# Graph layer: nearest-neighbour search, adjacency products, weighted gather and normalized output

A Trainium2 kernel in raw Bass, and a series of changes to it. Each change is traced through the code, then its result is given.

The main part walks `G` = 8 groups of `GT` = 8 row tiles: PE computes scores from `zst`, `zh` and `zl`, ACT copies them to `score`, and DVE and Pool search and gather neighbours. Beside this, each group but the last streams `NP` = 36 adjacency pieces: SP loads them into the four `raw` buffers inside `ring`, ACT or Pool rounds each into `ah`, and Pool writes the low part into `al`, which lies on the same bytes as `raw`. PE sums `xgh` and `xgl` times `ah`, and `xgh` times `al`, in two PSUM banks; ACT copies a finished block to `flush` and Pool's DMA writes it to `acc_dram` for group 0 and adds it there for the later groups. In group 6 every fourth piece is plain: PE multiplies `x_plain` by `raw` directly. Explicit semaphores (`ld_b`, `rounded`, `rounded_pool`, `rest`, `ah_read`, `prodb`) order the engines.

## The inputs

The reference program's inputs, by name, type and shape:

~~~text
x: float32 [8192, 128]
adj: float32 [8192, 8192]
L0_gnn_W1: float32 [128, 128]
L0_gnn_b1: float32 [128]
L0_gnn_W2: float32 [128, 128]
L0_gnn_b2: float32 [128]
~~~

## The kernel

This version passes the check below. Parts that the changes do not touch are left out, as marked.

~~~python
import itertools
import numpy as np
import concourse.bass as bass
from concourse import mybir
from contextlib import ExitStack
F32 = mybir.dt.float32
F32R = mybir.dt.float32r
U32 = mybir.dt.uint32
ALU = mybir.AluOpType
ACT = mybir.ActivationFunctionType
AX = mybir.AxisListType.X
N, D, P = 8192, 128, 128
T = N // P
BC = 512
B = N // BC
TB = BC // P
KNN, TOP = 4, 8
GT = 8
G = T // GT
HB = 9
EC = 2 * BC
NE = N // EC
SQH = B // 2
SLOTS_A, SLOTS_B = 14, 4
SLOTS_2, SLOTS_X = 6, 2
SLOTS_END = (0, 1, 2, 3, SLOTS_2, SLOTS_2 + B // TB)
SLOTS_Y = {16: 2 * B // 4, 17: 3 * B // 4}
X_FROM = {14: 2 * B // 4, 15: 3 * B // 4}
STREAM_END = 12
ORDER_2 = (0, B - 1, B - 2) + tuple(range(1, B - 2))
YB = 7
SUMS_EARLY = 2
STEP_2 = 3
LOW_AT = 10
ROW_BANKS = (2, 0, 3)
DEFER = (0, 1, 2, 3, 4, 4, 4, 3, 1, 0, 0, 0, 0, 0, 0, 0)
AHEAD = 3
RAW_T = 6
BY_POOL = 2
RESTS = 2
LIGHTS, HEAVIES = range(HB), range(HB, B)
LAST = (G - 1) * GT // TB
FIN = (0, 1, 9, 2, 10, 3, 11, 4, 5, 12, 6, 7, 13, 8, 14, 15)
FIN_AT = (24, 30, 36, 42, 49, 56, 62, 69, 75, 82, 89, 96, 103, 110, 116, 129)
OPEN_T, SUM_AFTER, ACC_AT = 6, 4, (9, 20, 40)
SLOT = TB * BC
PT = 2
PIECE = PT * BC
PIECES = GT // PT
RAW, SPLIT, BANKS = 4, 3, 2
FIRST_LOADS, PREP_BACK, PREP_ON = 3, 2, 1
SEEDED = (3, 4, 5, 6, 7, 2)
PLAIN_TILES = 2
ON_POOL = tuple(k for k in range(HB * (GT // 2)) if k % 3 == 2 or 31 <= k)
LN_EPS, D2_EPS, SLOPE = 1e-5, 1e-10, 0.1
C_ID, C_WIN = 0, P
WIN = P + 2 * (SQH - 1)
C_E = C_WIN + WIN
C_MASK = C_E + SQH * P
C_ALL = C_MASK + 2
# ... lines 61 to 69 left out
def held(b):
    return range(b - DEFER[b], b)
# ... lines 72 to 103 left out
def build(nc, x, at, W1, b1, W2, b2, consts, out, xs_dram, xh_dram, xl_dram, acc_dram):
# ... lines 105 to 112 left out
    def left(n):
        b, q = one[n]
        if (b, q) not in prod_at:
            return n + 2
        return n + 3 if q < b else B * (q + 1) + AHEAD + 4
# ... lines 118 to 120 left out
    def next_slot(n, may):
        def free_at(k):
            if now[k] is None:
                return -1
            if n >= n_one and now[k] < n_one and k in X_FROM:
                return n_one + SLOTS_B + 1
            return left(now[k]) if now[k] < n_one else now[k] + 3
        return min((free_at(k), k) for k in may)[1]
    for n in range(n_one + len(two)):
        if n < n_one - STREAM_END:
            k = next_slot(n, [*range(SLOTS_A), *(k for k, b in SLOTS_Y.items() if left(n) <= B * (b + 1)),
                              *(k for k, b in X_FROM.items() if left(n) <= B * b)])
        elif n < n_one:
            k = next_slot(n, SLOTS_END)
        else:
# ... lines 136 to 145 left out
    with ctx:
        top_of = {"next": -(-nc.sbuf_base // 64) * 64}
        def sb(name, shape, dt=F32, at=None):
            if at is None:
                at = top_of["next"]
                top_of["next"] += -(-int(np.prod(shape[1:])) * 4 // 64) * 64
            top_of[name] = at
            return nc.alloc_sbuf_tensor_at(name, shape, dt, offset=at)
        def sem(name):
            return ctx.enter_context(nc.semaphore(name))
        R1 = sb("R1", [P, 2 * N])
        R2 = sb("R2", [P, N])
        ring = sb("ring", [P, SLOTS_B, TB, BC])
        zh = sb("zh", [P, N], F32R)
        zl = sb("zl", [P, N], F32R)
        sqn = sb("sqn", [P, 2, BC], F32R)
        sel = sb("sel", [P, SQH, P], F32R)
        zst = sb("zst", [P, 2, 2, P], F32R)
        ident = sb("ident", [P, P])
        w1 = sb("w1", [P, D])
        b1r = sb("b1r", [P, D])
        w2 = sb("w2", [P, D])
        b2r = sb("b2r", [P, D])
        masks = sb("masks", [P, 2])
        ones = sb("ones", [P, 1])
        rowsum = sb("rowsum", [P, T])
        dsc = sb("dsc", [P, T])
        sq = sb("sq", [P, T])
        d2s = sb("d2s", [P, T])
        sval_t = sb("sval_t", [P, T * KNN])
        tiny = sb("tiny", [P, 5, GT])
        xs = R1[:, 0:N].rearrange("p (t d) -> p t d", d=D)
        cache = sb("cache", [P, SLOTS_A - SLOTS_2, TB, BC], at=top_of["zh"])
        slots_a = [ring[:, k] for k in range(SLOTS_B)]
        slots_a += [R1[:, N + k * SLOT:N + (k + 1) * SLOT].rearrange("p (k c) -> p k c", c=BC) for k in range(2)]
        slots_a += [cache[:, k] for k in range(SLOTS_A - SLOTS_2)]
        slots_a += [R1[:, k * SLOT:(k + 1) * SLOT].rearrange("p (k c) -> p k c", c=BC) for k in (2, 3)]
        slots_a += [R2[:, b * BC:b * BC + SLOT].rearrange("p (k c) -> p k c", c=BC) for b in SLOTS_Y.values()]
        total = R1[:, N + 2 * SLOT:N + 3 * SLOT]
        tmp = R1[:, 2 * N - SLOT:2 * N]
        half = tmp[:, 0:2 * BC]
        part = tmp[:, 3 * BC:4 * BC]
        e_raw = tmp[:, 0:SQH * P]
        y = tmp[:, 0:BC]
        zn = tmp[:, BC:2 * BC].rearrange("p (j d) -> p j d", j=TB)
        window = tmp[:, 2 * BC:2 * BC + WIN]
        junk = tmp[:, 2 * BC + 256:2 * BC + 256 + P]
        z2 = tmp[:, 3 * BC:4 * BC]
        score = [R1[:, 0:N], R1[:, N:2 * N]]
        raw = [ring[:, :].rearrange("p s k c -> p (s k c)")[:, i * PIECE:(i + 1) * PIECE]
               .rearrange("p (k c) -> p k c", k=PT) for i in range(RAW)]
        over = top_of["ring"] + RAW * PIECE * 4
        ah = sb("ah", [P, SPLIT, PT, BC], F32R, at=over)
        al = sb("al", [P, RAW, PT, BC], F32R, at=top_of["ring"])
        passed = sb("passed", [P, 4])
        x_plain = sb("x_plain", [P, PT, D], at=top_of["w1"])
        assert top_of["b1r"] == top_of["w1"] + D * 4
        xgh = sb("xgh", [P, GT, D], F32R, at=over + SPLIT * PIECE * 4)
        assert over + SPLIT * PIECE * 4 + GT * D * 4 <= top_of["ring"] + SLOTS_B * SLOT * 4
        acc = R2[:, 0:HB * BC]
        sq_row = {c: R2[:, i * EC:(i + 1) * EC].rearrange("p (b c) -> p b c", b=2) for i, c in enumerate(SEEDED[:-1])}
        over_sq = sb("over_sq", [P, 2, 2, BC], at=top_of["sqn"])
        sq_row[SEEDED[-1]] = over_sq[:, :, 1]
        at_ = [max(HB * BC, (len(SEEDED) - 1) * EC)]
        def cut(n):
            at_[0] += n
            return R2[:, at_[0] - n:at_[0]]
        xg = cut(GT * D).rearrange("p (j d) -> p j d", j=GT)
        flush = cut(BC)
        top = cut(GT * TOP).rearrange("p (j m) -> p j m", j=GT)
        place = cut(GT * TOP).bitcast(U32).rearrange("p (j m) -> p j m", j=GT)
        pairs = cut(GT * 2).rearrange("p (j m) -> p j m", j=GT)
# ... lines 218 to 220 left out
        sidx = cut(T * KNN).bitcast(U32).rearrange("p (t m) -> p t m", t=T)
        assert at_[0] + GT * D <= N
        xgl = sb("xgl", [P, GT, D], F32R, at=top_of["R2"] + 4 * at_[0])
        xsh = sb("xsh", [P, T, D], F32R, at=top_of["zh"])
        xsl = sb("xsl", [P, T, D], F32R, at=top_of["zl"])
        over1 = top_of["R1"] + 4 * N
        ah_2 = [sb(f"ah_2{k}", [P, TB, BC], F32R, at=over1 + k * SLOT * 4) for k in range(2)]
        al_2 = [sb(f"al_2{k}", [P, TB, BC], F32R, at=top_of["R1"] + k * SLOT * 4) for k in range(2)]
        x_last = sb("x_last", [P, 2, 2, TB, D], F32R, at=over1 + 2 * SLOT * 4)
        def half_of_xs(part, q):
            if q >= B - 2:
                return x_last[:, q - (B - 2), part]
            return (xsh, xsl)[part][:, q * TB:(q + 1) * TB]
        spare = R2[:, (B - 1) * BC:B * BC]
        raw_t = [R1[:, k * SLOT:(k + 1) * SLOT].rearrange("p (k c) -> p k c", c=BC) for k in range(3)]
        for name, where in (("raw_sq", top_of["sqn"]), ("raw_z", top_of["zl"] + 3 * SLOT * 4),
                            ("raw_ring", top_of["ring"] + 3 * SLOT * 4)):
            raw_t.append(sb(name, [P, TB, BC], at=where)[:, :, :])
        def low_tile(t):
            return xsl[:, t] if t < (G - 2) * GT else xsh[:, t + GT]
# ... lines 241 to 244 left out
        def cut1(n):
            bt[0] += n
            return R1[:, bt[0] - n:bt[0]]
# ... lines 248 to 254 left out
        def cut2(n):
            ct[0] += n
            return small[:, ct[0] - n:ct[0]]
# ... lines 258 to 261 left out
        PS = ctx.enter_context(nc.psum_tensor("PS", [P, 8, BC], F32))
# ... lines 263 to 308 left out
        seeded = sem("seeded")
        ah_read = sem("ah_read")
        rounded_pool = sem("rounded_pool")
        s_acc = sem("s_acc")
        s_acc_in = [sem(f"s_acc_in{k}") for k in range(len(ACC_AT))]
        ld_b = [sem(f"ld_b{s}") for s in range(RAW)]
        prodb = sem("prodb")
        flushed = sem("flushed")
        s_split = sem("s_split")
        s_xs = [sem(f"s_xs{k}") for k in range(G - 1)]
        ld_t = [sem(f"ld_t{k}") for k in range(RAW_T)]
        rounded = sem("rounded")
        rest = sem("rest")
        idx_ok = sem("idx_ok")
        xgh_ok = sem("xgh_ok")
        xg_first = sem("xg_first")
        x_plain_ok = sem("x_plain_ok")
        d2_ok = sem("d2_ok")
        pool3 = sem("pool3")
        taken = sem("taken")
        recip_ok = sem("recip_ok")
        xg_scaled = sem("xg_scaled")
        rnd_t = sem("rnd_t")
        al_pool = sem("al_pool")
        al_dve = sem("al_dve")
        prod_t = sem("prod_t")
        light_ok = sem("light_ok")
        s_gx = [[sem(f"s_gx{k}_{j}") for j in range(TB)] for k in range(2)]
        wt_ok = sem("wt_ok")
        gs_ok = sem("gs_ok")
        u_ok = sem("u_ok")
        yf_light = sem("yf_light")
# ... lines 341 to 349 left out
        class Link:
            def __init__(self, eng, own, base):
                self.eng, self.own, self.base, self.n = eng, own, base, 0
            def __call__(self, ins):
                self.n += 1
                ins.then_inc(self.own, 1)
                self.eng.wait_ge(self.own, self.base + self.n)
        def hold(eng):
            eng.sem_inc(gate, 1)
        def bcast(ap, n):
            return ap.unsqueeze(len(ap.shape)).to_broadcast(list(ap.shape) + [n])
        def refine(link, eng, r, y0, a, y1):
            link(eng.tensor_tensor(a, y0, y0, ALU.mult))
            link(eng.tensor_tensor(a, a, r, ALU.mult))
            hold(eng)
            link(eng.tensor_scalar(a, a, -0.5, 1.5, ALU.mult, ALU.add))
            link(eng.tensor_tensor(y1, y0, a, ALU.mult))
        def newton(link, r, root, y0, a, y1):
            link(nc.vector.reciprocal(y0, root))
            refine(link, nc.vector, r, y0, a, y1)
# ... lines 370 to 380 left out
        def free_of_stage_1(eng, k):
            m = last_in[k]
            eng.wait_ge(rows_added, (B - 1) * (m // B) + max(m % B, 1))
            if one[m] in prod_at:
                eng.wait_ge(prod1, prod_at[one[m]])
        for n, (b, q) in enumerate(two):
            last_quad[b] = n + 1
        CHAIN = 9
        def is_seeded(first, j, c):
            return c in SEEDED and not (first and j < PLAIN_TILES)
        def pair(first, j, c):
            k = c % 2 if first and j == 0 else c % 3
            return PS[:, (0, 2, 6)[k]:(0, 2, 6)[k] + 2]
        def rounds(k):
            return sum(i in ON_POOL for i in range(k))
        def wait_rounded(eng, g, k):
            if k in ON_POOL:
                eng.wait_ge(rounded_pool, rounds(NP) * g + rounds(k) + 1)
            else:
                eng.wait_ge(rounded, (NP - rounds(NP)) * g + k - rounds(k) + 1)
        def is_first(n):
            return isinstance(n, int) and n == 0
# ... lines 403 to 407 left out
        def wait_rest(eng, u, part_=RESTS - 1):
            if place_of[u] < BY_POOL:
                eng.wait_ge(al_pool, place_of[u] + 1)
            else:
                eng.wait_ge(al_dve, RESTS * (place_of[u] - BY_POOL) + part_ + 1)
        def wait_halves_free(eng, u):
            if place_of[u] >= 2:
                eng.wait_ge(prod_t, halved[place_of[u] - 2] + 1)
        def wait_yf(eng, f):
            if FIN[f] in LIGHTS:
                eng.wait_ge(yf_light, n_light[f])
            else:
                eng.wait_ge(yf_heavy, n_heavy[f])
        NP, LATE, LATE_IN, GAP = HB * PIECES, 10, 18, 5
        early, late = NP - LATE, LATE
        turn = [[[] for _ in range(NE)] for _ in range(GT)]
        for k in range(late):
            at_k = (2 * k + 1) * LATE_IN // (2 * late)
            turn[at_k // NE][at_k % NE].append((2, early + k))
        for k in range(early):
            at_k = 2 * NE + GAP + ((k + 1) * ((GT - 2) * NE - GAP) - 1) // early
            turn[at_k // NE][at_k % NE].append((1, k))
        turn_last = [[[bk for bk in cell if bk[0] == 2] for cell in row] for row in turn]
        for k in range(NP):
            at_k = 2 * NE + GAP + ((k + 1) * ((GT - 2) * NE - GAP) - 1) // NP
            turn_last[at_k // NE][at_k % NE].append((1, k))
        def is_last(g):
            return isinstance(g, int) and g == G - 1
        def pieces_at(g, j, c):
            table = turn_last if isinstance(g, int) and g == G - 1 else turn
            return [(back, k) for back, k in table[j][c] if not isinstance(g, int) or g >= back]
        def is_plain(g, k):
            return isinstance(g, int) and g == G - 2 and k % PIECES == 0
        def prepared(at):
            cells = [[[] for _ in range(NE)] for _ in range(GT)]
            for k in range(NP):
                u = at[k - PREP_BACK] + PREP_ON if k >= PREP_BACK else at[NP + k - PREP_BACK] + PREP_ON - GT * NE
                back = 1 + u // (GT * NE)
                cells[u // NE % GT][u % NE].append((back, k))
            return cells
        at_late = {early + k: GT * NE + (2 * k + 1) * LATE_IN // (2 * late) for k in range(late)}
        at_of = {**{k: 2 * NE + GAP + ((k + 1) * ((GT - 2) * NE - GAP) - 1) // early for k in range(early)}, **at_late}
        at_last = {k: 2 * NE + GAP + ((k + 1) * ((GT - 2) * NE - GAP) - 1) // NP for k in range(NP)}
        prep = prepared(at_of)
        prep_last = [[[bk for bk in cell if bk[0] == 2] for cell in row] for row in prep]
        for k in range(NP):
            u = at_last[k - PREP_BACK] + PREP_ON if k >= PREP_BACK else at_late[NP + k - PREP_BACK] + PREP_ON - GT * NE
            u = min(u, GT * NE - 1)
            prep_last[u // NE][u % NE].append((1, k))
        def prepared_at(g, j, c):
            table = prep_last if isinstance(g, int) and g == G - 1 else prep
            return [(back, k) for back, k in table[j][c] if not isinstance(g, int) or g >= back]
        @block.sync
        def _(sp):
# ... lines 462 to 464 left out
            sp.dma_start(masks[:, :], consts[:, C_MASK:C_MASK + 2]).then_inc(s_const, 16)
            sp.dma_start(w1[:, :], W1).then_inc(s_const, 16)
            sp.dma_start(w2[:, :], W2).then_inc(s_const, 16)
            sp.dma_start(b1r[:, :], b1.partition_broadcast(P)).then_inc(s_const, 16)
            sp.dma_start(b2r[:, :], b2.partition_broadcast(P)).then_inc(s_const, 16)
            for n, (b, q) in enumerate(one + two):
# ... lines 471 to 476 left out
                elif m is not None:
                    sp.wait_ge(rows_added, (B - 1) * (m // B) + max(m % B, 1))
                    if one[m] in prod_at:
                        sp.wait_ge(prod1, prod_at[one[m]])
                sp.dma_start(slots_a[slot_of[n]], at[b, q]).then_inc(ld_a[slot_of[n]], 16)
                if n < n_one and n % B == B // 2:
                    for k, b_from in X_FROM.items():
# ... lines 484 to 488 left out
            sp.wait_ge(y_ok, B)
            sp.dma_start(xg, x[:, 0:GT]).then_inc(s_xn, 16)
            def group_loads(g, first):
                for k in range(NP):
                    ib, p = k // PIECES, k % PIECES
                    if not first or k >= RAW:
                        sp.wait_ge(prodb, g * NP + (k - RAW + 1))
                    half = p % (TB // PT) * PT
                    src = at[ib, bass.ds(g * (GT // TB) + p // (TB // PT), 1), :, half:half + PT, :]
                    sp.dma_start(raw[k % RAW], src.rearrange("o p k c -> p (o k) c")).then_inc(ld_b[k % RAW], 16)
                    if k == FIRST_LOADS - 1:
                        sp.wait_ge(xg_ok, g + 1)
                        dst = xs_dram[bass.ds(g * GT * P, GT * P)]
                        sp.dma_start(dst.rearrange("(t p) d -> p t d", p=P), xg).then_inc(s_xg, 16)
                        dst = xh_dram[bass.ds(g, 1)].rearrange("o p t d -> p (o t) d")
                        sp.dma_start(dst, xgh[:, :, :].bitcast(F32)).then_inc(s_split, 16)
                        dst = xl_dram[bass.ds(g, 1)].rearrange("o p t d -> p (o t) d")
                        sp.dma_start(dst, xgl[:, :, :].bitcast(F32)).then_inc(s_split, 16)
                        sp.wait_ge(s_xg, 16 * (g + 1))
                        sp.dma_start(xg, x[:, bass.ds((g + 1) * GT, GT)]).then_inc(s_xn, 16)
            group_loads(0, True)
            with sp.Fori(1, G - 1) as g:
                group_loads(g, False)
            def load_t(u):
                b, h = tail[u]
                if u >= RAW_T and plain[u - RAW_T]:
                    sp.wait_ge(prod_t, u - RAW_T + 1)
                elif u >= RAW_T:
                    wait_rest(sp, u - RAW_T)
                sp.dma_start(raw_t[u % RAW_T], at[b, h]).then_inc(ld_t[u % RAW_T], 16)
            def load_xs(g):
                low = g if g < G - 2 else G - 1
                sp.dma_start(xsh[:, g * GT:(g + 1) * GT].bitcast(F32), xh_dram[g]).then_inc(s_xs[g], 16)
                dst = (xsl if g < G - 2 else xsh)[:, low * GT:(low + 1) * GT].bitcast(F32)
                sp.dma_start(dst, xl_dram[g]).then_inc(s_xs[g], 16)
# ... lines 524 to 533 left out
            load_t(4)
            sp.wait_ge(prodb, NP * (G - 1))
            load_t(5)
            for u in range(RAW_T, len(tail)):
# ... lines 538 to 549 left out
        def _(pe):
# ... lines 551 to 564 left out
            def row_sums(b):
                pe.wait_ge(part_ok, b + 1)
                if b >= 1:
                    pe.wait_ge(sums_read, b)
                for j in range(TB):
                    i = pe.matmul(PS[:, YB, j:j + 1], part[:, j * P:(j + 1) * P], ones[:, :], start=True, stop=True)
                i.then_inc(summed, 1)
# ... lines 572 to 597 left out
            def squares(pi):
                b = blocks2[pi]
                k = b % SQH
                pe.wait_ge(z2_ok, pi + 1)
                pe.matmul(PS[:, 6 + b // SQH], window[:, 2 * (SQH - 1 - k):2 * (SQH - 1 - k) + P], z2,
                          start=b in (0, B - 1), stop=b in (SQH - 1, B - 3)).then_inc(sqs, 1)
# ... lines 604 to 631 left out
            def scores(g, j, c, first):
# ... lines 633 to 641 left out
                if on_seed:
                    pe.wait_ge(seeded, len(SEEDED) * (GT * g + j - PLAIN_TILES) + c - SEEDED[-1] + 1)
                elif not (first and j == 0):
                    pe.wait_ge(copied, NE * (GT * g + j) + (c - 2 if c >= 3 else (-1, 0, -2)[c]))
                elif c >= 2:
                    pe.wait_ge(copied, c - 1)
                for h in range(2):
                    cc = 2 * c + h
                    bank = pair(first, j, c)[:, h]
                    cols = slice(cc * BC, (cc + 1) * BC)
                    pe.matmul(bank, zst[:, par, 0], zh[:, cols], start=not on_seed, stop=False, skip_group_check=True)
                    pe.matmul(bank, zst[:, par, 0], zl[:, cols], start=False, stop=False, skip_group_check=True)
                    i = pe.matmul(bank, zst[:, par, 1], zh[:, cols], start=False, stop=on_seed, skip_group_check=True)
                if not on_seed:
                    if first and j == 0 and c % (NE // 2) == 0:
                        pe.wait_ge(sqn_ok, 1 + c // (NE // 2))
                    for h in range(2):
                        cc = 2 * c + h
                        i = pe.matmul(pair(first, j, c)[:, h], sel[:, cc % SQH], sqn[:, cc // SQH], start=False,
                                      stop=True, skip_group_check=True)
                i.then_inc(gram, 1)
            def squares_row(i):
                c = SEEDED[i]
                before = [k for k in range(i) if SEEDED[k] % 3 == c % 3]
                if before:
                    pe.wait_ge(sq_row_ok, before[-1] + 1)
                else:
                    pe.wait_ge(copied, PLAIN_TILES * NE)
                for h in range(2):
                    cc = 2 * c + h
                    m = pe.matmul(pair(False, 0, c)[:, h], sel[:, cc % SQH], sqn[:, cc // SQH], start=True, stop=True)
                m.then_inc(sq_rows, 1)
            def piece(g, k):
                if k and not is_plain(g, k - 1):
                    second_half(g, k - 1)
                ib, p, s = k // PIECES, k % PIECES, k % SPLIT
                bank = PS[:, 4 + ib % BANKS]
                if p == 0:
                    if not (isinstance(g, int) and g == 0 and ib < BANKS):
                        pe.wait_ge(flushed, HB * g + max(ib - BANKS + 1, 0))
                if is_plain(g, k):
                    pe.wait_ge(x_plain_ok, 1)
                    pe.wait_ge(ld_b[k % RAW], 16 * ((NP // RAW) * g + k // RAW + 1))
                    for kk in range(PT):
                        i = pe.matmul(bank, x_plain[:, kk], raw[k % RAW][:, kk], start=kk == 0, stop=False)
                        i.then_inc((ah_read, prodb)[kk], 1)
                    return
                if ib == 0 and p < 2:
                    pe.wait_ge((xg_first, xg_ok)[p], g + 1)
                wait_rounded(pe, g, k)
                for kk in range(PT):
                    t = p * PT + kk
                    pe.matmul(bank, xgh[:, t], ah[:, s, kk], start=p == 0 and kk == 0, stop=False)
                    i = pe.matmul(bank, xgl[:, t], ah[:, s, kk], start=False, stop=False)
                i.then_inc(ah_read, 1)
                if k == NP - 1:
                    second_half(g, k)
            def second_half(g, k):
                ib, p = k // PIECES, k % PIECES
                pe.wait_ge(rest, NP * g + k + 1)
                for kk in range(PT):
                    i = pe.matmul(PS[:, 4 + ib % BANKS], xgh[:, p * PT + kk], al[:, k % RAW, kk], start=False,
                                  stop=p == PIECES - 1 and kk == PT - 1)
                i.then_inc(prodb, 1)
            def group_pe(g):
                for j in range(GT):
# ... lines 708 to 787 left out
        def _(act):
            saved = 0
            def high_half(q):
                act.wait_ge(xs_ok, q + 1)
                if q < B - 2:
                    free_of_stage_1(act, SLOTS_2 + q // TB)
                else:
                    act.wait_ge(part_ok, B)
                act.activation(half_of_xs(0, q), xs[:, q * TB:(q + 1) * TB], ACT.Copy).then_inc(xh_ok, 1)
            def round_2(n):
                act.wait_ge(ld_a[slot_of[n_one + n]], turn_of[n_one + n])
                if n < 2:
                    free_of_stage_1(act, SLOTS_B + n)
                else:
                    act.wait_ge(prod2, n - 1)
                act.activation(ah_2[n % 2][:, :, :], slots_a[slot_of[n_one + n]], ACT.Copy).then_inc(rnd_2, 1)
            for b in range(B):
                if b == B - 1:
# ... lines 806 to 832 left out
            def z_split(pi):
                b = blocks2[pi]
                act.wait_ge(zt, pi + 1)
                act.activation(zh[:, b * BC:(b + 1) * BC], PS[:, 5], ACT.Copy)
                if pi >= 1:
                    act.wait_ge(sqs, pi)
                act.activation(z2, PS[:, 5], ACT.Square).then_inc(z2_ok, 1)
# ... lines 840 to 849 left out
            def s_of_distances(g):
                act.wait_ge(dist_ok, g + 1)
                act.activation(dist, dist, ACT.Sqrt).then_inc(act3, 1)
                act.wait_ge(act3, g + 1)
                act.activation(near, dist, ACT.Exp, scale=-0.5).then_inc(near_ok, 1)
            def root_of_sums(g):
                act.wait_ge(r2_ok, g + 1)
                act.activation(tiny[:, 1], tiny[:, 0], ACT.Sqrt).then_inc(root2_ok, 1)
            def round_piece(g, k):
                turns = (NP // RAW) * g + k // RAW + 1
                n = NP * g + k
                act.wait_ge(ld_b[k % RAW], 16 * turns)
                if not (isinstance(g, int) and n < SPLIT):
                    act.wait_ge(ah_read, n - SPLIT + 1)
                    act.wait_ge(rest, n - SPLIT + 1)
                act.activation(ah[:, k % SPLIT], raw[k % RAW], ACT.Copy).then_inc(rounded, 1)
            def flush_unit(g, ib):
                act.wait_ge(prodb, PIECES * (HB * g + ib + 1))
                if not (isinstance(g, int) and g == 0 and ib == 0):
                    act.wait_ge(s_acc, 16 * (HB * g + ib))
                act.activation(flush, PS[:, 4 + ib % BANKS], ACT.Copy).then_inc(flushed, 1)
            def copy_squares(i):
                act.wait_ge(y_ok, B)
                act.wait_ge(sq_rows, i + 1)
                act.activation(sq_row[SEEDED[i]], pair(False, 0, SEEDED[i]), ACT.Copy).then_inc(sq_row_ok, 1)
            def seed(c):
                act.activation(pair(False, 0, c), sq_row[c], ACT.Copy).then_inc(seeded, 1)
            def group_act(g):
                first = isinstance(g, int) and g == 0
                for j in range(GT):
                    for c in range(NE):
# ... lines 881 to 888 left out
                        act.activation(score[j % 2][:, c * EC:(c + 1) * EC].rearrange("p (b c) -> p b c", b=2),
                                       pair(first, j, c), ACT.Copy).then_inc(copied, 1)
                        if first and (j, c) == (PLAIN_TILES - 1, NE - 1):
                            for i in range(len(SEEDED)):
# ... lines 893 to 897 left out
                            z_squares(B - 1)
                        if first and (j, c) == (0, 1):
                            z_split(B - 1)
                        if not first and (j, c) == (1, 3):
                            s_of_distances(g - 1)
                        if not first and (j, c) == (1, 6):
                            root_of_sums(g - 1)
                        if c + 3 in SEEDED and not (first and j < PLAIN_TILES):
                            act.wait_ge(copied, NE * (GT * g + j) + c + 1)
                            seed(c + 3)
                        last = is_last(g) and j == GT - 1
                        if c == SEEDED[-1] + 3 and not (first and j < PLAIN_TILES) and not last:
                            act.wait_ge(copied, NE * (GT * g + j) + c + 1)
                            seed(SEEDED[-1])
                        for back, k in prepared_at(g, j, c):
                            if k not in ON_POOL and is_plain(g - back, k):
                                act.activation(passed[:, 0:1], ones[:, :], ACT.Copy).then_inc(rounded, 1)
                            elif k not in ON_POOL:
                                round_piece(g - back, k)
                        if (j, c) == (2, 3) and not (isinstance(g, int) and g < 2):
                            flush_unit(g - 2, HB - 1)
                        for back, k in pieces_at(g, j, c):
                            if k and k % PIECES == 0:
                                flush_unit(g - back, k // PIECES - 1)
            group_act(0)
            for g in (1, 2):
                group_act(g)
            with act.Fori(3, G - 1) as g:
                group_act(g)
            group_act(G - 1)
            flush_unit(G - 2, HB - 1)
            act.wait_ge(prodb, NP * (G - 1))
            def round_t(u):
                act.wait_ge(ld_t[u % RAW_T], 16 * (u // RAW_T + 1))
                wait_halves_free(act, u)
                act.activation(ah_t[place_of[u] % 2][:, :, :], raw_t[u % RAW_T], ACT.Copy).then_inc(rnd_t, 1)
            def load_xb(f):
                if f >= 2:
                    act.wait_ge(out_ok, f - 1)
                act.dma_start(xb[f % 2], x[:, FIN[f] * TB:(FIN[f] + 1) * TB]).then_inc(s_xb[f % 2], 16)
            def weigh(f, j):
                act.wait_ge(s_gx[f % 2][j], 16 * KNN * (f // 2 + 1))
                t = FIN[f] * TB + j
                for m in range(KNN):
                    i = act.activation(gx[f % 2][:, j, m], gx[f % 2][:, j, m], ACT.Copy, scale=sval[:, t, m:m + 1])
                i.then_inc(wt_ok, 1)
            def heavy_y(f):
                act.wait_ge(u_ok, f + 1)
                if f >= 2:
                    act.wait_ge(v_ok, f - 1)
                act.activation(yf[f % 2], PS[:, (FIN[f] - HB) % 2], ACT.Copy).then_inc(yf_heavy, 1)
            def root_var(f):
                act.wait_ge(var_ok, f + 1)
                act.activation(rstd[f % 2], mv[f % 2][:, :, 1], ACT.Sqrt).then_inc(std_ok, 1)
# ... lines 952 to 959 left out
            def store(f):
                act.wait_ge(out_ok, f + 1)
                act.dma_start(out[:, FIN[f] * TB:(FIN[f] + 1) * TB], res[f % 2]).then_inc(s_out[f % 2], 16)
# ... lines 963 to 989 left out
        def _(pool):
            def stationary(g, j, first):
                if not (first and j < 2):
                    pool.wait_ge(gram, NE * (GT * g + j - 1))
                    hold(pool)
                t = (GT * g + j) * P
                pool.tensor_copy(zst[:, j % 2, 0], zh[:, bass.ds(t, P)]).then_inc(st_ok, 1)
                pool.tensor_copy(zst[:, j % 2, 1], zl[:, bass.ds(t, P)]).then_inc(st_ok, 1)
            def add_unit(g, ib):
                pool.wait_ge(flushed, HB * g + ib + 1)
                hold(pool)
                if is_first(g):
                    pool.dma_start(acc_dram[ib], flush).then_inc(s_acc, 16)
                else:
                    pool.dma_start(acc_dram[ib], flush, accum_op=ALU.add).then_inc(s_acc, 16)
            def rest_of_piece(g, k):
                n = NP * g + k
                if k in ON_POOL:
                    pool.wait_ge(ld_b[k % RAW], 16 * ((NP // RAW) * g + k // RAW + 1))
                    hold(pool)
                    if not (isinstance(g, int) and n < SPLIT):
                        pool.wait_ge(ah_read, n - SPLIT + 1)
                        hold(pool)
                        pool.wait_ge(rest, n - SPLIT + 1)
                        hold(pool)
                    pool.tensor_copy(ah[:, k % SPLIT], raw[k % RAW]).then_inc(rounded_pool, 1)
                wait_rounded(pool, g, k)
                pool.tensor_tensor(al[:, k % RAW], raw[k % RAW], ah[:, k % SPLIT].bitcast(F32), ALU.subtract)\
                    .then_inc(rest, 1)
            def take_first(g):
                if not is_first(g):
# ... lines 1021 to 1060 left out
            def scale_xg(g):
                pool.wait_ge(s_xn, 16 * (g + 1))
                hold(pool)
                pool.wait_ge(d2_ok, g + 1)
                hold(pool)
                pool.tensor_tensor(xg, xg, bcast(tiny[:, 4], D), ALU.mult).then_inc(xg_scaled, 1)
            def high_of_xg(g):
                if not is_first(g):
                    pool.wait_ge(prodb, NP * g)
                    hold(pool)
                    pool.wait_ge(s_split, 32 * g)
                    hold(pool)
                pool.wait_ge(xg_scaled, g + 1)
                hold(pool)
                pool.tensor_copy(xgh[:, 0:PT], xg[:, 0:PT]).then_inc(xgh_ok, 1)
                pool.wait_ge(xgh_ok, 2 * g + 1)
                hold(pool)
                pool.tensor_tensor(xgl[:, 0:PT], xg[:, 0:PT], xgh[:, 0:PT].bitcast(F32), ALU.subtract)\
                    .then_inc(xg_first, 1)
                pool.tensor_copy(xgh[:, PT:GT], xg[:, PT:GT]).then_inc(xgh_ok, 1)
            def low_of_xg(g):
                pool.wait_ge(xgh_ok, 2 * g + 2)
                hold(pool)
                pool.tensor_tensor(xgl[:, PT:GT], xg[:, PT:GT], xgh[:, PT:GT].bitcast(F32), ALU.subtract)\
                    .then_inc(xg_ok, 1)
            def group_pool(g):
                first = isinstance(g, int) and g == 0
                for j in range(GT):
                    if j < GT - 1:
                        stationary(g, j + 1, first)
                    elif not (isinstance(g, int) and g == G - 1):
                        stationary(g + 1, 0, False)
                    for c in range(NE):
                        if not first and (j, c) == (1, 1):
                            take_others(g - 1)
                        if not first and (j, c) == (1, 4):
                            near_sums(g - 1)
                        if not first and (j, c) == (2, 0):
                            scale_of_rows(g - 1)
                        if (j, c) == (3, 0) and not is_last(g):
                            take_first(g)
                        if not first and (j, c) == (2, 0):
                            scale_xg(g - 1)
                        if not first and (j, c) == (2, 2):
                            high_of_xg(g - 1)
                        if is_last(g) and (j, c) == (2, 2):
                            pool.tensor_copy(x_plain[:, :, :], xg[:, 0:PT]).then_inc(x_plain_ok, 1)
                        if not first and (j, c) == (2, 2):
                            low_of_xg(g - 1)
                        if (j, c) == (2, 3) and not (isinstance(g, int) and g < 2):
                            add_unit(g - 2, HB - 1)
                        for back, k in prepared_at(g, j, c):
                            if is_plain(g - back, k):
                                if k in ON_POOL:
                                    pool.tensor_copy(passed[:, 1:2], ones[:, :]).then_inc(rounded_pool, 1)
                                pool.tensor_copy(passed[:, 2:3], ones[:, :]).then_inc(rest, 1)
                            else:
                                rest_of_piece(g - back, k)
                        for back, k in pieces_at(g, j, c):
                            if k and k % PIECES == 0:
                                add_unit(g - back, k // PIECES - 1)
            pool.wait_ge(z2_ok, 2 + GT // TB)
            pool.wait_ge(zl_ok, 2 + GT // TB)
            stationary(0, 0, True)
            group_pool(0)
            for g in (1, 2):
                group_pool(g)
            with pool.Fori(3, G - 1) as g:
                group_pool(g)
            group_pool(G - 1)
            add_unit(G - 2, HB - 1)
            for u in range(BY_POOL):
                pool.wait_ge(rnd_t, u + 1)
# ... lines 1134 to 1136 left out
            dst = xs_dram[(G - 1) * GT * P:G * GT * P]
            pool.dma_start(dst.rearrange("(t p) d -> p t d", p=P), xg).then_inc(s_xg_last, 16)
            pool.wait_ge(idx_ok, G)
            pool.wait_ge(s_xg, 16 * (G - 1))
# ... lines 1141 to 1151 left out
        def _(v):
            link = Link(v, dve, 0)
            v.memset(ones[:, :], 1.0).then_inc(dve, 1)
            link.n += 1
            v.wait_ge(s_const, 16 * 8)
# ... lines 1157 to 1168 left out
            def add_tiles(b):
                v.wait_ge(rows_added, (B - 1) * (b + 1))
                link(v.tensor_tensor(half, total[:, 0:2 * BC], total[:, 2 * BC:4 * BC], ALU.add))
                v.tensor_tensor(part, half[:, 0:BC], half[:, BC:2 * BC], ALU.add).then_inc(part_ok, 1)
            def read_sums(b):
                v.wait_ge(summed, b + 1)
                v.tensor_copy(rowsum[:, b * TB:(b + 1) * TB], PS[:, YB, 0:TB]).then_inc(sums_read, 1)
# ... lines 1176 to 1182 left out
            def low_half(q):
                v.wait_ge(xh_ok, q - halves[0] + 1)
                if q < B - 2:
                    free_of_stage_1(v, SLOTS_2 + B // TB + q // TB)
                v.tensor_tensor(half_of_xs(1, q), xs[:, q * TB:(q + 1) * TB], half_of_xs(0, q).bitcast(F32),
                                ALU.subtract).then_inc(xl_ok, 1)
# ... lines 1189 to 1227 left out
            def make_zl(pi):
                b = blocks2[pi]
                cols = slice(b * BC, (b + 1) * BC)
                v.wait_ge(z2_ok, pi + 1)
                v.tensor_tensor(zl[:, cols], PS[:, 5], zh[:, cols].bitcast(F32), ALU.subtract).then_inc(zl_ok, 1)
# ... lines 1233 to 1302 left out
            def last_scale_of_rows(lk):
                v.wait_ge(root2_ok, G)
                newton(lk, tiny[:, 0], tiny[:, 1], tiny[:, 3], tiny[:, 2], tiny[:, 4])
                lk(v.tensor_copy(d2s[:, (G - 1) * GT:T], tiny[:, 4]))
            def scale_last_xg(g):
                v.wait_ge(s_xn, 16 * (g + 1))
                v.tensor_tensor(xg, xg, bcast(tiny[:, 4], D), ALU.mult).then_inc(xg_ok, 1)
            def group_dve(g):
                for j in range(GT):
                    find(g, j)
# ... lines 1313 to 1324 left out
            def light_sum(b):
                v.wait_ge(prod_t, tail.index((b, B - 1)) + 1)
                v.wait_ge(s_acc_in[b * len(ACC_AT) // HB], 16)
                cols = acc[:, b * BC:(b + 1) * BC]
                v.tensor_tensor(cols, cols, PS[:, 2 + b % 2], ALU.add).then_inc(light_ok, 1)
            def neighbours(f, j):
                v.wait_ge(wt_ok, TB * f + j + 1)
                lt(v.tensor_tensor(gx[f % 2][:, j, 0:2], gx[f % 2][:, j, 0:2], gx[f % 2][:, j, 2:4], ALU.add))
                if f >= 2:
                    v.wait_ge(u_ok, f - 1)
                v.tensor_tensor(gs[f % 2][:, j], gx[f % 2][:, j, 0], gx[f % 2][:, j, 1], ALU.add).then_inc(gs_ok, 1)
# ... lines 1336 to 1342 left out
            def add_bias(f):
                v.wait_ge(s_xb[f % 2], 16 * (f // 2 + 1))
                lt(v.tensor_tensor(xb[f % 2], xb[f % 2], b2r[:, :].unsqueeze(1).to_broadcast([P, TB, D]), ALU.add))
# ... lines 1346 to 1360 left out
            def scale_and_shift(f):
                v.wait_ge(std_ok, f + 1)
                lt(v.reciprocal(rstd[f % 2], rstd[f % 2]))
                v.scalar_tensor_tensor(shift[f % 2], mv[f % 2][:, :, 0], -1.0, rstd[f % 2], ALU.mult, ALU.mult)\
                 .then_inc(shift_ok, 1)
# ... lines 1366 to 1395 left out
def kernel(x, adj, L0_gnn_W1, L0_gnn_b1, L0_gnn_W2, L0_gnn_b2):
# ... lines 1397 to 1407 left out
    ins = {k: nc.dram_tensor(k, a.shape, F32, kind="ExternalInput").ap() for k, a in arrays.items()}
    out = nc.dram_tensor("out", (P, T, D), F32, kind="ExternalOutput").ap()
    xs_dram = nc.dram_tensor("xs_dram", (N, D), F32, kind="Internal").ap()
    xh_dram, xl_dram = (nc.dram_tensor(n, (G, P, GT, D), F32, kind="Internal").ap() for n in ("xh_dram", "xl_dram"))
    acc_dram = nc.dram_tensor("acc_dram", (HB, P, BC), F32, kind="Internal").ap()
# ... lines 1413 to 1416 left out
~~~

## The check

Each version is built for the chip and then run in the instruction-level simulator with its race detector on. The run must end, and the outputs must be finite and agree with the reference within bounds. A version can fail by a data race (a PSUM bank conflict among them), a semaphore race, a deadlock, NaN or inf, wrong values, a read of memory that it has not written, or a refusal by the build. The simulator fills memory that was never written with NaN and refuses most reads of bytes that still belong to an earlier tile.

## Change 1, to the kernel above

~~~diff
--- before.py
+++ after.py
@@ -197,7 +197,6 @@
         over = top_of["ring"] + RAW * PIECE * 4
         ah = sb("ah", [P, SPLIT, PT, BC], F32R, at=over)
         al = sb("al", [P, RAW, PT, BC], F32R, at=top_of["ring"])
-        passed = sb("passed", [P, 4])
         x_plain = sb("x_plain", [P, PT, D], at=top_of["w1"])
         assert top_of["b1r"] == top_of["w1"] + D * 4
         xgh = sb("xgh", [P, GT, D], F32R, at=over + SPLIT * PIECE * 4)
@@ -911,7 +910,7 @@
                             seed(SEEDED[-1])
                         for back, k in prepared_at(g, j, c):
                             if k not in ON_POOL and is_plain(g - back, k):
-                                act.activation(passed[:, 0:1], ones[:, :], ACT.Copy).then_inc(rounded, 1)
+                                act.sem_inc(rounded, 1)
                             elif k not in ON_POOL:
                                 round_piece(g - back, k)
                         if (j, c) == (2, 3) and not (isinstance(g, int) and g < 2):
@@ -1111,9 +1110,11 @@
                             add_unit(g - 2, HB - 1)
                         for back, k in prepared_at(g, j, c):
                             if is_plain(g - back, k):
+                                pool.sem_inc(rest, 1)
+                                hold(pool)
                                 if k in ON_POOL:
-                                    pool.tensor_copy(passed[:, 1:2], ones[:, :]).then_inc(rounded_pool, 1)
-                                pool.tensor_copy(passed[:, 2:3], ones[:, :]).then_inc(rest, 1)
+                                    pool.sem_inc(rounded_pool, 1)
+                                    hold(pool)
                             else:
                                 rest_of_piece(g - back, k)
                         for back, k in pieces_at(g, j, c):
~~~

The change drops the tile `passed` and replaces the small copies that raised `rounded`, `rounded_pool` and `rest` for plain pieces with direct `sem_inc` calls, raising `rest` before `rounded_pool`. Two things are to be checked: whether a `rest` count met in `second_half` or `round_piece` implies that every earlier subtraction into `al` has finished, and whether a count met in `wait_rounded` implies that the piece's `ah` is written.

Group 6 counts `rest` from 6 × 36 = 216: pieces 0 and 1 bring 218, piece 2 brings 219, plain piece 4 brings 221. By `prep_last`, Pool reaches piece 2 in cell (2, 7), piece 3 in (3, 0), piece 4 in (3, 1). Pieces 2 and 3 raise `rest` when their subtraction into `al` completes; piece 4 runs `pool.sem_inc(rest, 1)`. The Trainium skill's PSUM page says a sequencer instruction waits for earlier instructions to be dispatched, not completed. Piece 3's own wait asks `rounded` for 129, and that rounding needs `rest` 217 only. So piece 4's increment can turn 218 into 219 while piece 2's subtraction still runs. `second_half(6, 2)` waits for `rest` to reach 219 and could then multiply an unfinished `al[:, 2]`.

For `rounded_pool`, each Pool rounding is followed by Pool's own `wait_rounded`, so that count holds. `act.sem_inc(rounded, 1)` repeats the weakness: piece 16's, in cell (4, 7) where neither `seed` branch runs, follows `round_piece(6, 15)`. It stands fourteen cells after the `rest` race, which is met first.

Verdict: it fails with a semaphore race.

Result: the version failed with a semaphore race.

~~~text
SemaphoreRace: Pool (I-15101) increments semaphore 206:rest from 220 to 221 and is not ordered after PE (I-7931)'s wait for it >= 219, which can be met by Pool (I-15094) (incremented it to 219) and also by this update: on hardware the wait may pass after either.
~~~

## Change 2, to the kernel above

~~~diff
--- before.py
+++ after.py
@@ -163,8 +163,8 @@
         zst = sb("zst", [P, 2, 2, P], F32R)
         ident = sb("ident", [P, P])
         w1 = sb("w1", [P, D])
+        w2 = sb("w2", [P, D])
         b1r = sb("b1r", [P, D])
-        w2 = sb("w2", [P, D])
         b2r = sb("b2r", [P, D])
         masks = sb("masks", [P, 2])
         ones = sb("ones", [P, 1])
@@ -197,9 +197,6 @@
         over = top_of["ring"] + RAW * PIECE * 4
         ah = sb("ah", [P, SPLIT, PT, BC], F32R, at=over)
         al = sb("al", [P, RAW, PT, BC], F32R, at=top_of["ring"])
-        passed = sb("passed", [P, 4])
-        x_plain = sb("x_plain", [P, PT, D], at=top_of["w1"])
-        assert top_of["b1r"] == top_of["w1"] + D * 4
         xgh = sb("xgh", [P, GT, D], F32R, at=over + SPLIT * PIECE * 4)
         assert over + SPLIT * PIECE * 4 + GT * D * 4 <= top_of["ring"] + SLOTS_B * SLOT * 4
         acc = R2[:, 0:HB * BC]
@@ -322,7 +319,6 @@
         idx_ok = sem("idx_ok")
         xgh_ok = sem("xgh_ok")
         xg_first = sem("xg_first")
-        x_plain_ok = sem("x_plain_ok")
         d2_ok = sem("d2_ok")
         pool3 = sem("pool3")
         taken = sem("taken")
@@ -672,20 +668,13 @@
                     m = pe.matmul(pair(False, 0, c)[:, h], sel[:, cc % SQH], sqn[:, cc // SQH], start=True, stop=True)
                 m.then_inc(sq_rows, 1)
             def piece(g, k):
-                if k and not is_plain(g, k - 1):
+                if k:
                     second_half(g, k - 1)
                 ib, p, s = k // PIECES, k % PIECES, k % SPLIT
                 bank = PS[:, 4 + ib % BANKS]
                 if p == 0:
                     if not (isinstance(g, int) and g == 0 and ib < BANKS):
                         pe.wait_ge(flushed, HB * g + max(ib - BANKS + 1, 0))
-                if is_plain(g, k):
-                    pe.wait_ge(x_plain_ok, 1)
-                    pe.wait_ge(ld_b[k % RAW], 16 * ((NP // RAW) * g + k // RAW + 1))
-                    for kk in range(PT):
-                        i = pe.matmul(bank, x_plain[:, kk], raw[k % RAW][:, kk], start=kk == 0, stop=False)
-                        i.then_inc((ah_read, prodb)[kk], 1)
-                    return
                 if ib == 0 and p < 2:
                     pe.wait_ge((xg_first, xg_ok)[p], g + 1)
                 wait_rounded(pe, g, k)
@@ -910,9 +899,7 @@
                             act.wait_ge(copied, NE * (GT * g + j) + c + 1)
                             seed(SEEDED[-1])
                         for back, k in prepared_at(g, j, c):
-                            if k not in ON_POOL and is_plain(g - back, k):
-                                act.activation(passed[:, 0:1], ones[:, :], ACT.Copy).then_inc(rounded, 1)
-                            elif k not in ON_POOL:
+                            if k not in ON_POOL:
                                 round_piece(g - back, k)
                         if (j, c) == (2, 3) and not (isinstance(g, int) and g < 2):
                             flush_unit(g - 2, HB - 1)
@@ -1103,19 +1090,12 @@
                             scale_xg(g - 1)
                         if not first and (j, c) == (2, 2):
                             high_of_xg(g - 1)
-                        if is_last(g) and (j, c) == (2, 2):
-                            pool.tensor_copy(x_plain[:, :, :], xg[:, 0:PT]).then_inc(x_plain_ok, 1)
                         if not first and (j, c) == (2, 2):
                             low_of_xg(g - 1)
                         if (j, c) == (2, 3) and not (isinstance(g, int) and g < 2):
                             add_unit(g - 2, HB - 1)
                         for back, k in prepared_at(g, j, c):
-                            if is_plain(g - back, k):
-                                if k in ON_POOL:
-                                    pool.tensor_copy(passed[:, 1:2], ones[:, :]).then_inc(rounded_pool, 1)
-                                pool.tensor_copy(passed[:, 2:3], ones[:, :]).then_inc(rest, 1)
-                            else:
-                                rest_of_piece(g - back, k)
+                            rest_of_piece(g - back, k)
                         for back, k in pieces_at(g, j, c):
                             if k and k % PIECES == 0:
                                 add_unit(g - back, k // PIECES - 1)
~~~

The change removes the plain path, with `x_plain`, `passed` and `x_plain_ok`, so every piece is split into `ah` and `al`, and it places `w2` before `b1r`. Two things are to be checked: whether the former plain pieces of group `G - 2` advance `rounded`, `rounded_pool`, `rest`, `ah_read` and `prodb` as their waits expect, and whether nothing left depends on `b1r` lying directly after `w1`.

`ON_POOL` holds 15 of 36 pieces, so a group owes `rounded` 21, `rounded_pool` 15, and `rest`, `ah_read` and `prodb` 36 each. The former plain pieces 0, 4, ..., 32 now take the general route: 8, 20 and 32 are rounded by Pool, six by ACT, and each passes once through `rest_of_piece`, `piece` and `second_half`, one increment apiece. `round_piece(6, 0)` waits for `ld_b[0]` 880, the 55th load of `raw[0]`, and for `ah_read` and `rest` 214, which free `ah[:, 0]` from piece 33 of group 5. PE then needs `xg_first` 7 from `high_of_xg(6)`, which needs `prodb` 216; the tables place that product in cell (2, 1), before piece 0's cell (2, 6). `raw[0]` is reloaded after `prodb` 217, raised by the last read of `al[:, 0]`.

`w1`, `w2`, `b1r` and `b2r` take 512 bytes each, so the exchange moves only `w2` and `b1r`. What spanned `w1` and `b1r` was the 1024-byte `x_plain`, removed with its assert. The constant loads address both tensors by name.

Verdict: it passes the check.

Result: the version passed the check.

## Change 3, to the kernel above

~~~diff
--- before.py
+++ after.py
@@ -672,7 +672,7 @@
                     m = pe.matmul(pair(False, 0, c)[:, h], sel[:, cc % SQH], sqn[:, cc // SQH], start=True, stop=True)
                 m.then_inc(sq_rows, 1)
             def piece(g, k):
-                if k and not is_plain(g, k - 1):
+                if k:
                     second_half(g, k - 1)
                 ib, p, s = k // PIECES, k % PIECES, k % SPLIT
                 bank = PS[:, 4 + ib % BANKS]
~~~

The change makes `piece` call `second_half` for the preceding piece whenever `k` is nonzero, including when that piece was plain. Two things are to be checked: whether `al[:, k % RAW]` holds the low half of a plain piece when `second_half` multiplies it by `xgh`, and whether `prodb` rises exactly once per piece, as the waits in `group_loads` and `flush_unit` assume.

`al` is allocated `at=top_of["ring"]` and `raw` is cut from the start of `ring`, so `al[:, 0]` and `raw[0]` are the same 4096 bytes per partition. An ordinary piece gets its low half by Pool's subtraction into `al[:, k % RAW]`. For plain piece 0 of group 6, Pool runs only `pool.tensor_copy(passed[:, 2:3], ones[:, :])`, which raises `rest` to 217; the last write to those bytes is SP's load through `ring`. `piece(6, 1)` now calls `second_half(6, 0)`, whose wait for 217 is met, and its matmul reads `al[:, 0]` while the bytes belong to `ring`. The check refuses that read. A chip would be harmed too: the bytes hold the whole raw piece, already multiplied by `x_plain` in that bank, or data of piece 4, whose load `prodb` 217 already allows, so a wrong product would be added.

`piece(6, 0)` raises `prodb` at `kk` = 1, and `second_half(6, 0)` raises it again: 45 increments for 36 pieces, which frees buffers early. That second fault comes later, because the extra increment sits on the last matmul that performs the refused reads.

Verdict: it reads memory that it has not written, or goes out of bounds.

Result: the version read memory that it had not written, or went out of bounds.

~~~text
RuntimeError: Attempt to read data for sbuf tensor al_72 (id: 29) accessed memory that's potentially conflicting with
  - ring_51 (line 153, 
~~~
